# A change to a kernel

A Trainium2 kernel in raw Bass. Each change is traced through the code before it is run; then its result is given, and at the end why.

## The inputs

The reference program's inputs, by name, type and shape:

~~~text
L0_attn_x: float32 [16, 512, 128]
L0_attn_Wq: float32 [128, 128]
L0_attn_bq: float32 [128]
L0_attn_Wk: float32 [128, 128]
L0_attn_bk: float32 [128]
L0_attn_Wv: float32 [128, 128]
L0_attn_bv: float32 [128]
L0_attn_Wo: float32 [128, 128]
L0_attn_bo: float32 [128]
L0_attn_orf: float32 [32, 8]
L0_ffn_gate_W: float32 [128, 8]
L0_ffn_gate_b: float32 [8]
L0_ffn_W1: float32 [8, 128, 512]
L0_ffn_b1: float32 [8, 512]
L0_ffn_W2: float32 [8, 512, 128]
L0_ffn_b2: float32 [8, 128]
L0_c: float32 [16, 128]
L0_wmod: float32 [128, 768]
~~~

## The kernel

This version passes the check below. Parts that the changes do not touch are left out, as marked.

~~~python
from contextlib import ExitStack
import numpy as np
import concourse.bass as bass
from concourse import mybir
F32 = mybir.dt.float32
BF16 = mybir.dt.bfloat16
I32 = mybir.dt.int32
ACT = mybir.ActivationFunctionType
ALU = mybir.AluOpType
AX = mybir.AxisListType
B, L, D = 16, 512, 128
NH, DH, M = 16, 8, 32
E, DFF = 8, 512
P = 128
LT = L // P
NT = B * LT
NC = NH * M // P
CW = D // NC
FC = DFF // P
NBLK = NT + E
U = 8
R4 = 4
PITCH = NT * P + P
PADROW = E * PITCH
H2, X2, GT, ID, PW = 0, D, 2 * D, 3 * D, 3 * D + 8
NOROW = 1 << 20
FEPS = 1e-6
LNEPS = 1e-5
GMIN = 0.25
WB2, WB1 = DFF, DFF + D
WB = WB1 + FC
KP = P + 2
ROWS = 4
GA, SB, CB, GB = range(ROWS)
W_KA, W_KB, W_QA, W_QB, W_V, W_O = (i * P for i in range(6))
W_ORF = 6 * P
W_GATE = W_ORF + 2 * P
W_BIAS = W_GATE + CW
W_CT = W_BIAS + 4
W_END = W_CT + B
C_ID, C_MASK, C_TRI, C_NORM = 0, P, 2 * P, 3 * P
C_PREF = C_NORM + 2 * P
C_LIST = C_PREF + E
C_BLK = C_LIST + E
C_NUM = C_BLK + NBLK
C_PAD = C_NUM + LT
C_END = C_PAD + 1
R_BV, R_BO, R_GB = 0, D, 2 * D
R_END = R_GB + E
class Batch:
    def __init__(self, i, r):
        self.i, self.r = i, r
        self.v, self.half, self.par = 2 * i + r, i + r // 2, r % 2
    def __add__(self, n):
        return Batch(self.i, self.r + n)
def over_batches(eng, batch):
    batch(Batch(0, 0), first=True)
    batch(Batch(0, 1), second=True)
    batch(Batch(0, 2))
    with eng.Fori(1, B // 2 - 2) as i:
        batch(Batch(i, 1))
        batch(Batch(i, 2))
    batch(Batch(B // 2 - 2, 1))
    batch(Batch(B // 2 - 2, 2), ahead=False)
    batch(Batch(B // 2 - 1, 1), ahead=False, last=True)
class Steps:
    def __init__(self, eng, sem, base):
        self.eng, self.sem, self.base, self.n = eng, sem, base, 0
    def mark(self, instruction):
        instruction.then_inc(self.sem, 1)
        self.n += 1
    def wait(self):
        self.eng.wait_ge(self.sem, self.base + self.n)
def build(nc, x, weights, consts, rows, wmod, firsts, w2, out):
    lists = nc.dram_tensor("experts_lists", [PADROW + P, PW], F32).ap()
    mods = nc.dram_tensor("modulation_rows", [B, ROWS * D], F32).ap()
    with ExitStack() as ctx:
        def sb(name, shape, dt=F32):
            return ctx.enter_context(nc.sbuf_tensor(name, shape, dt))
        def pb(name):
            return ctx.enter_context(nc.psum_tensor(name, [P, 512], F32))
        def sem(name):
            return ctx.enter_context(nc.semaphore(name))
# ... lines 84 to 86 left out
        csb = sb("csb", [P, C_END])
# ... lines 88 to 91 left out
        ones32 = sb("ones32", [P, CW])
# ... lines 93 to 121 left out
        oT = sb("oT", [P, L])
        wo = sb("wo", [P, D])
        bog = sb("bog", [P, D])
        pay = [sb(f"pay{n}", [P, LT, PW]) for n in range(2)]
# ... lines 126 to 128 left out
        ones_bf = sb("ones_bf", [P, P], BF16)
# ... lines 130 to 133 left out
        seen = sb("seen", [P, E], BF16)
# ... lines 135 to 139 left out
        cnt_i = sb("cnt_i", [P, E], I32)
        cnt_b = sb("cnt_b", [P, E], I32)
        nblk = sb("nblk", [P, E])
        endblk = sb("endblk", [P, E])
        blk_ge = sb("blk_ge", [P, NBLK, E])
        blk_f = sb("blk_f", [P, NBLK])
        blk_r = sb("blk_r", [P, NBLK])
        blk_e = sb("blk_e", [P, NBLK], I32)
        blk_row = sb("blk_row", [P, NBLK], I32)
        xin = [sb(f"xin{u}", [P, PW]) for u in range(U)]
        xT = [sb(f"xT{u}", [P, P]) for u in range(2)]
        firsts_c = [sb(f"firsts_c{u}", [P, WB]) for u in range(R4)]
        g = [qf[:, u, :] for u in range(R4)]
        yb = [sb(f"yb{u}", [P, D]) for u in range(R4)]
        ids = [sb(f"ids{u}", [P, 1], I32) for u in range(R4)]
        F = [pb("ps_feat0"), pb("ps_feat1")]
        KV, G = pb("ps_kv"), pb("ps_den")
        H, I = pb("ps_out"), pb("ps_gate")
        PJ = [pb("ps_proj0"), pb("ps_proj1")]
        HID = [F[0], F[1], KV, G]
        XT = [H, I]
        Y = PJ
        ident = csb[:, C_ID:C_ID + P]
        mask = csb[:, C_MASK:C_MASK + P]
# ... lines 164 to 208 left out
        s_oT = sem("oT_ready")
# ... lines 210 to 220 left out
        s_lgT = sem("gateT_ready")
        s_lgt = sem("gate_transposed")
# ... lines 223 to 225 left out
        s_seen = sem("seen_updated")
        s_slot = sem("slots_ready")
        s_scat = [sem("rows_scattered_even"), sem("rows_scattered_odd")]
        s_end = sem("table_step")
        s_cnt = sem("count_product")
        s_cnti = sem("counts_ready")
        s_blk = sem("block_table_ready")
        s_xin = [sem(f"block_in{u}") for u in range(U)]
        s_bt = sem("block_transposed")
        s_bT = sem("block_T_ready")
# ... lines 236 to 238 left out
        s_y = sem("result_product")
        s_yb = sem("result_ready")
        s_yst = sem("result_step")
        s_yout = [sem(f"result_out{u}") for u in range(R4)]
        block = ctx.enter_context(nc.Block())
        def apart(eng):
            eng.wait_ge(s_w, 16)
        def snapped(eng, value):
            return value if isinstance(value, int) else eng.snap(value)
        @block.sync
        def _(sp):
# ... lines 250 to 265 left out
            with sp.Fori(1, B // 2) as i:
                for parity in range(2):
                    sp.wait_ge(s_x[parity], 16 * i)
                    load_x(2 * i + parity, parity)
            sp.dma_start(firsts_sb[:], firsts).then_inc(s_w1, 16)
            sp.dma_start(w2sb[:, :].rearrange("p (e c d) -> p e c d", e=E, c=FC),
                         w2.rearrange("e (c p) d -> p e c d", p=P)).then_inc(s_w2, 16)
            sp.wait_ge(s_pset, 5)
            sp.dma_start(lists[PADROW:PADROW + P, :], padding[:]).then_inc(s_pad, 16)
            sp.wait_ge(s_cnti, 1)
            for e in range(E):
                count = sp.value_load(cnt_i[0:1, e:e + 1], min_val=0, max_val=NT * P)
                sp.dma_start(lists[bass.ds(count + e * PITCH, P), :], padding[:]).then_inc(s_pad, 16)
            def load_block(k, u):
                row = sp.value_load(blk_row[0:1, bass.ds(k, 1)], min_val=0, max_val=PADROW)
                sp.dma_start(xin[u][:], lists[bass.ds(row, P), :]).then_inc(s_xin[u], 16)
            for n in range(2):
                sp.wait_ge(s_scat[n], 16 * LT * B // 2)
            sp.wait_ge(s_pad, 16 * (E + 1))
            sp.wait_ge(s_blk, 1)
            for u in range(U):
                load_block(u, u)
            with sp.Fori(0, NBLK // U - 1) as i:
                for u in range(U):
                    sp.wait_ge(s_yb, i * U + (u + 1))
                    load_block(i * U + (U + u), u)
        @block.gpsimd
        def _(pool):
            g_ = nc.gpsimd
            g_.memset(mhalf[:], -0.5).then_inc(s_pset, 1)
            g_.memset(padding[:], 0.0).then_inc(s_pset, 1)
            for n in range(2):
                g_.memset(pay[n][:, :, ID:PW], 0.0).then_inc(s_pset, 1)
            def rstd(b, which):
                ve, out_, ready, done = ((ve1, rstd1, s_var1, s_rstd1), (ve2, rstd2, s_var2, s_rstd2))[which]
                pool.wait_ge(ready, b.v + 1)
                g_.tensor_tensor(out_[:], ve[:], mhalf[:], ALU.pow).then_inc(done, 1)
# ... lines 303 to 318 left out
            def experts_input(b):
                h2 = pay[b.par][:, :, H2:H2 + D]
                apart(pool)
                pool.wait_ge(s_xn2, b.v + 1)
                g_.tensor_tensor(h2, xn2[:], modb[:, bass.ds(b.v, 1), CB, :].to_broadcast([P, LT, D]), ALU.mult)\
                    .then_inc(s_h2m, 1)
                apart(pool)
                pool.wait_ge(s_h2m, b.v + 1)
                g_.tensor_tensor(h2, h2, modb[:, bass.ds(b.v, 1), SB, :].to_broadcast([P, LT, D]), ALU.add)\
                    .then_inc(s_h2, 1)
            def scatter(b):
                value = snapped(pool, b.v + 1)
                apart(pool)
                pool.wait_ge(s_slot, value)
                pool.wait_ge(s_gb, value)
                for t in range(LT):
                    g_.indirect_dma_start(out=lists, in_=pay[b.par][:, t, :], in_offset=None,
                                          out_offset=bass.IndirectOffsetOnAxis(ap=slot[b.par][:, t:t + 1], axis=0))\
                        .then_inc(s_scat[b.par], 16)
            def batch(b, first=False, second=False, last=False, ahead=True):
                if first:
                    pool.wait_ge(s_r, 16)
                    pool.wait_ge(s_mb, 16)
                gated(b, first)
                if not first:
                    rstd(b + -1, 1)
                    experts_input(b + -1)
                if not first and not second:
                    scatter(b + -2)
                if ahead:
                    rstd(b + 2, 0)
            rstd(Batch(0, 0), 0)
            rstd(Batch(0, 1), 0)
            over_batches(pool, batch)
            end = Batch(0, B)
            rstd(end + -1, 1)
            experts_input(end + -1)
            scatter(end + -2)
            scatter(end + -1)
            rows_out = out.rearrange("b l d -> (b l) d")
            last_row = pool.to_reg(B * L - 1)
            def store(k, u):
                value = pool.to_reg(2 * k + 2)
                apart(pool)
                pool.wait_ge(s_yst, value)
                y = yb[u % R4]
                g_.tensor_tensor(y[:], y[:], xin[u][:, X2:X2 + D], ALU.add).then_inc(s_yb, 1)
                value = pool.to_reg(k + 1)
                apart(pool)
                pool.wait_ge(s_yb, value)
                g_.indirect_dma_start(out=rows_out, in_=yb[u % R4][:], in_offset=None,
                                      out_offset=bass.IndirectOffsetOnAxis(ap=ids[u % R4][:, 0:1], axis=0),
                                      bounds_check=last_row, oob_is_err=False).then_inc(s_yout[u % R4], 16)
            with pool.Fori(0, NBLK // U) as i:
                for u in range(U):
                    store(i * U + u, u)
            for u in range(R4):
                pool.wait_ge(s_yout[u], 16 * NBLK // R4)
        @block.scalar
        def _(act):
            a = nc.scalar
            act.wait_ge(s_w, 16)
            a.activation(silu[:, 0, :], wsb[:, W_CT:W_CT + B], ACT.Exp, scale=-1.0).then_inc(s_silue, 1)
            def squares(b, i):
# ... lines 383 to 385 left out
            def values(b, i):
                a.activation(stack[i][0:64, :], PJ[i % 2][0:64, :], ACT.Identity,
                             bias=wsb[0:64, W_BIAS + i:W_BIAS + i + 1]).then_inc(s_qv, 1)
            def feature(b, j):
                act.wait_ge(s_feat, 2 * NC * b.v + j + 1)
                src = F[j % 2][:, :]
                if j < LT:
                    dst, src = kf[:, j, :, 0:P], src.rearrange("p (c m) -> p c m", c=NC)
                else:
                    dst = qf[:, j - LT, :]
                a.activation(dst, src, ACT.Exp).then_inc(s_exp, 1)
            def h2T_copy(b):
                act.wait_ge(s_h2t, b.v + 1)
                a.activation(h2T[:], I[:], ACT.Copy).then_inc(s_h2T, 1)
            def gate_rows(b):
                if not (isinstance(b.half, int) and b.half == 0):
                    value = snapped(act, 16 * LT * b.half)
                    apart(act)
                    act.wait_ge(s_scat[b.par], value)
                a.activation(pay[b.par][:, :, GT:GT + D],
                             modb[:, bass.ds(b.v, 1), GB, :].to_broadcast([P, LT, D]), ACT.Copy).then_inc(s_gb, 1)
# ... lines 407 to 431 left out
                    values(Batch(0, 0), n)
            over_batches(act, batch)
            end = Batch(0, B)
            h2T_copy(end + -1)
            gate_rows(end + -1)
            def copy_xT(k, u):
                act.wait_ge(s_bt, k + 1)
                a.activation(xT[u % 2][:], XT[u % 2][:, 0:P], ACT.Copy).then_inc(s_bT, 1)
            def turn(i, last=False):
                for u in range(U):
                    if not (last and u == U - 1):
                        copy_xT(i * U + (u + 1), u + 1)
                    act.wait_ge(s_hid, i * U + (u + 1))
                    for c in range(FC):
                        ins = a.activation(g[u % R4][:, c * P:(c + 1) * P], HID[u % R4][:, c * P:(c + 1) * P],
                                           ACT.Gelu, bias=firsts_c[u % R4][:, WB1 + c:WB1 + c + 1])
                    ins.then_inc(s_gelu, 1)
            act.wait_ge(s_blk, 1)
            copy_xT(0, 0)
            with act.Fori(0, NBLK // U - 1) as i:
                turn(i)
            turn(NBLK // U - 1, last=True)
        @block.vector
        def _(dve):
# ... lines 456 to 518 left out
            def normalise(b, which, first=False):
                mv, rstd, xn, rdy, done = ((mv1, rstd1, xn1, s_rstd1, s_xn1), (mv2, rstd2, xn2, s_rstd2, s_xn2))[which]
                dve.wait_ge(rdy, b.v + 1)
                if not first:
                    dve.wait_ge(s_h2m if which else s_t1, b.v)
                for t in range(LT):
                    ins = v.tensor_scalar(xn[:, t, :], ln_row(b, which, t), mv[:, t, 0:1], rstd[:, t:t + 1],
                                          ALU.subtract, ALU.mult)
                ins.then_inc(done, 1)
# ... lines 528 to 531 left out
            def values(b, i):
                dve.wait_ge(s_proj, 5 * b.v + i + 1)
                v.tensor_scalar(stack[i][0:64, :], PJ[i % 2][0:64, :], wsb[0:64, W_BIAS + i:W_BIAS + i + 1], None,
                                ALU.add).then_inc(s_kval, 1)
# ... lines 536 to 549 left out
            def attention(b):
# ... lines 551 to 553 left out
                dve.wait_ge(s_num, b.v + 1)
                v.scalar_tensor_tensor(out=oT[:], in0=KV[:], scalar=kveps[:, 0:1], in1=rden[:],
                                       op0=ALU.add, op1=ALU.mult).then_inc(s_oT, 1)
            def residual(b):
                dve.wait_ge(s_op, b.v + 1)
                dve.wait_ge(s_xb, b.v + 1)
                if not (isinstance(b.half, int) and b.half == 0):
                    dve.wait_ge(s_scat[b.par], 16 * LT * b.half)
                v.tensor_tensor(pay[b.par][:, :, X2:X2 + D], H[:, :].rearrange("p (t d) -> p t d", t=LT),
                                xall[:, bass.ds(b.v * LT, LT), :], ALU.add).then_inc(s_x2, 1)
            def second_stats(b):
                value = snapped(dve, b.v + 1)
                apart(dve)
                dve.wait_ge(s_x2, value)
                stats(b, 1)
            def gateT(b):
                dve.wait_ge(s_lg, b.v + 1)
                v.tensor_copy(lgT[:], I[:, 0:P]).then_inc(s_lgT, 1)
# ... lines 572 to 588 left out
            def slots(b):
# ... lines 590 to 597 left out
                s.mark(v.tensor_tensor(rk[:], rk[:], oh[:], ALU.mult))
                s.wait()
                v.tensor_scalar(num[:], num[:], float(L), None, ALU.add)
                s.mark(v.tensor_reduce(out=slot_f[:], in_=rk[:], op=ALU.add, axis=AX.X))
                s.wait()
                v.tensor_copy(slot[b.par][:], slot_f[:]).then_inc(s_slot, 1)
            def batch(b, first=False, second=False, last=False, ahead=True):
                v_values(b)
                if not last:
                    normalise(b + 1, 0)
                if not first and not second:
                    experts(b + -2)
                if not first:
                    residual(b + -1)
                if not first:
                    second_stats(b + -1)
                if not last:
                    modulate(b + 1)
                if not first:
                    normalise(b + -1, 1, first=second)
                kv_values(b, first)
                if not first and not second:
                    slots(b + -2)
                if not last:
                    values(b + 1, 0)
                    values(b + 1, 1)
                if ahead:
                    first_stats(b + 2)
                attention(b)
                if not first:
                    gateT(b + -1)
# ... lines 629 to 635 left out
            values(start, 1)
            dve.wait_ge(s_r, 16)
            over_batches(dve, batch)
            experts(end + -2)
            residual(end + -1)
            second_stats(end + -1)
            normalise(end + -1, 1)
            slots(end + -2)
            gateT(end + -1)
            experts(end + -1)
            slots(end + -1)
            s = Steps(dve, s_end, 0)
            dve.wait_ge(s_cnt, 1)
            v.tensor_copy(cnt_i[:], F[0][:, 0:E]).then_inc(s_cnti, 1)
            s.mark(v.tensor_scalar(nblk[:], F[0][:, 0:E], float(P - 1), None, ALU.add))
            s.wait()
            s.mark(v.tensor_copy(cnt_b[:], nblk[:]))
            s.wait()
            s.mark(v.tensor_scalar(cnt_b[:], cnt_b[:], P.bit_length() - 1, None, ALU.arith_shift_right))
            s.wait()
            s.mark(v.tensor_copy(nblk[:], cnt_b[:]))
            s.wait()
            s.mark(v.tensor_tensor_scan(out=endblk[:], data0=ones32[:, 0:E], data1=nblk[:], initial=0.0,
                                        op0=ALU.mult, op1=ALU.add))
            s.wait()
            numbers = csb[:, C_BLK:C_BLK + NBLK]
            s.mark(v.tensor_tensor(blk_ge[:], numbers.unsqueeze(2).to_broadcast([P, NBLK, E]),
                                   endblk[:, :].unsqueeze(1).to_broadcast([P, NBLK, E]), ALU.is_ge))
            s.wait()
            s.mark(v.tensor_reduce(out=blk_f[:], in_=blk_ge[:], op=ALU.add, axis=AX.X))
            s.wait()
            s.mark(v.tensor_tensor(blk_ge[:], blk_ge[:], nblk[:, :].unsqueeze(1).to_broadcast([P, NBLK, E]), ALU.mult))
            s.wait()
            s.mark(v.tensor_reduce(out=blk_r[:], in_=blk_ge[:], op=ALU.add, axis=AX.X))
            s.wait()
            s.mark(v.scalar_tensor_tensor(out=blk_r[:], in0=blk_r[:], scalar=-1.0, in1=numbers,
                                          op0=ALU.mult, op1=ALU.add))
            s.wait()
            s.mark(v.scalar_tensor_tensor(out=blk_r[:], in0=blk_f[:], scalar=float(PITCH // P), in1=blk_r[:],
                                          op0=ALU.mult, op1=ALU.add))
            s.wait()
            v.tensor_scalar(blk_f[:], blk_f[:], float(E - 1), None, ALU.min)
            s.mark(v.tensor_scalar(blk_r[:], blk_r[:], float(P), float(PADROW), ALU.mult, ALU.min))
            s.wait()
            v.tensor_copy(blk_e[:], blk_f[:])
            v.tensor_copy(blk_row[:], blk_r[:]).then_inc(s_blk, 1)
            dve.wait_ge(s_blk, 1)
            dve.wait_ge(s_w1, 16)
            def expert_of(k):
                return dve.value_load(blk_e[0:1, bass.ds(k, 1)], min_val=0, max_val=E - 1)
            def copy_firsts(i, u):
                k = i * U + u
                e = expert_of(k)
                if not (isinstance(k, int) and k < R4):
                    apart(dve)
                    dve.wait_ge(s_yst, 2 * k - (2 * R4 - 1))
                v.tensor_copy(firsts_c[u % R4][:], firsts_sb[:, bass.ds(e * WB, WB)]).then_inc(s_fc, 1)
            def gated_result(i, u):
                k = i * U + u
                y, ring = yb[u % R4], u % R4
                dve.wait_ge(s_y, k + 1)
                if not (isinstance(k, int) and k < R4):
                    dve.wait_ge(s_yout[ring], 16 * (i * (U // R4) + u // R4))
                v.tensor_tensor(y[:], Y[u % 2][:, 0:D], firsts_c[ring][:, WB2:WB2 + D], ALU.add).then_inc(s_yst, 1)
                v.tensor_copy(ids[ring][:], xin[u % U][:, ID:ID + 1].bitcast(I32))
                dve.wait_ge(s_yst, 2 * k + 1)
                v.tensor_tensor(y[:], y[:], xin[u % U][:, GT:GT + D], ALU.mult).then_inc(s_yst, 1)
            def turn(i, first=False, last=False):
                for u in range(U):
                    if not (first and u < 2):
                        gated_result(i, u - 2)
                    if not (last and u >= U - 2):
                        copy_firsts(i, u + 2)
            copy_firsts(0, 0)
            copy_firsts(0, 1)
            turn(0, first=True)
            with dve.Fori(1, NBLK // U - 1) as i:
                turn(i)
            turn(NBLK // U - 1, last=True)
            for u in range(2):
                gated_result(NBLK // U - 1, U - 2 + u)
        @block.tensor
        def _(pe):
            mm, tr = nc.tensor.matmul, nc.tensor.transpose
# ... lines 720 to 796 left out
                    ins = mm(KV[c * CW:(c + 1) * CW, :], kvm[:, c * CW:(c + 1) * CW], qf[:, c, :],
                             start=True, stop=True)
                ins.then_inc(s_num, 1)
            def out_project(b, last=False):
                pe.wait_ge(s_oT, b.v + 1)
                pe.wait_ge(s_wo, b.v + 1)
                if not last:
                    pe.wait_ge(s_hT, b.v + 2)
                for t in range(LT):
                    ins = mm(H[:, t * P:(t + 1) * P], oT[:, t * P:(t + 1) * P], wo[:], start=True, stop=True)
                ins.then_inc(s_op, 1)
            def transpose_h2(b, first=False):
                pe.wait_ge(s_h2, b.v + 1)
                if not first:
                    pe.wait_ge(s_slot, b.v)
                for t in range(LT):
                    ins = tr(I[:, t * P:(t + 1) * P], pay[b.par][:, t, H2:H2 + D], ident)
                ins.then_inc(s_h2t, 1)
            def gate(b):
                pe.wait_ge(s_h2T, b.v + 1)
                for t in range(LT):
                    ins = mm(I[t * CW:(t + 1) * CW, 0:P], wsb[:, W_GATE:W_GATE + CW], h2T[:, t * P:(t + 1) * P],
                             start=True, stop=True)
                ins.then_inc(s_lg, 1)
            def gate_transpose(b):
                pe.wait_ge(s_lgT, b.v + 1)
                tr(I[:, P:2 * P], lgT[:], ident).then_inc(s_lgt, 1)
            def rank(b, first=False):
                pe.wait_ge(s_oh, b.v + 1)
                if not first:
                    pe.wait_ge(s_seen, b.v)
                out_ = I[:, 2 * P:2 * P + LT * E].rearrange("p (t e) -> p t e", t=LT)
                mm(out_, tri[:], oh[:], start=True, stop=False)
                for t in range(1, LT):
                    mm(out_[:, t:LT, :], ones_bf[:], oh[:, 0:LT - t, :], start=False, stop=False)
                mm(out_, ones_bf[:], seen[:, :].unsqueeze(1).to_broadcast([P, LT, E]), start=False, stop=True)\
                    .then_inc(s_rank, 1)
            def batch(b, first=False, second=False, last=False, ahead=True):
                feature(b, 0, first)
                feature(b, 1, first)
                project(b, 4)
                if not first and not second:
                    gate_transpose(b + -2)
                if not first:
                    out_project(b + -1)
# ... lines 842 to 845 left out
                kv_product(b, first)
                if not first and not second:
                    rank(b + -2, first=isinstance(b.v, int) and b.v == 2)
                feature(b, LT + 2)
                feature(b, LT + 3)
                if not last:
                    project(b + 1, 0)
# ... lines 853 to 868 left out
            for i in range(4):
                project(start, i, first=True)
            over_batches(pe, batch)
            gate_transpose(end + -2)
            out_project(end + -1, last=True)
            rank(end + -2)
            transpose_h2(end + -1)
            gate(end + -1)
            gate_transpose(end + -1)
            rank(end + -1)
            pe.wait_ge(s_seen, B)
            mm(F[0][:, 0:E], ones_bf[:], seen[:], start=True, stop=True).then_inc(s_cnt, 1)
            pe.wait_ge(s_blk, 1)
            pe.wait_ge(s_w2, 16)
            def transpose_block(k, u, loads):
                pe.wait_ge(s_xin[u % U], 16 * loads)
                tr(XT[u % 2][:, 0:P], xin[u % U][:, H2:H2 + D], ident).then_inc(s_bt, 1)
            def hidden(k, u):
                pe.wait_ge(s_fc, k + 1)
                pe.wait_ge(s_bT, k + 1)
                for c in range(FC):
                    ins = mm(HID[u % R4][:, c * P:(c + 1) * P], firsts_c[u % R4][:, c * P:(c + 1) * P], xT[u % 2][:],
                             start=True, stop=True)
                ins.then_inc(s_hid, 1)
# ... lines 893 to 898 left out
                    ins = mm(Y[u % 2][:, 0:D], g[u % R4][:, c * P:(c + 1) * P], w2sb[:, bass.ds(e * DFF + c * D, D)],
                             start=(c == 0), stop=(c == FC - 1))
                ins.then_inc(s_y, 1)
            def turn(i, first=False, last=False):
                for u in range(U):
                    k = i * U + u
                    if not (last and u == U - 1):
                        transpose_block(k + 1, u + 1, i + 1 + (u + 1) // U)
                    hidden(k, u)
                    if not (first and u < 2):
                        second(k - 2, (u - 2) % U, early=first and u < 4)
            transpose_block(0, 0, 1)
            turn(0, first=True)
            with pe.Fori(1, NBLK // U - 1) as i:
                turn(i)
            turn(NBLK // U - 1, last=True)
            for u in range(2):
# ... lines 916 to 918 left out
_OUT = (B, L, D)
def _constants():
# ... lines 921 to 927 left out
        c[64 + r, C_NORM + head * M:C_NORM + (head + 1) * M] = -1.0 / (2.0 * DH ** 0.5)
    c[:, C_PREF:C_PREF + E] = np.arange(E, 0, -1)
    c[:, C_LIST:C_LIST + E] = np.arange(E) * PITCH
    c[:, C_BLK:C_BLK + NBLK] = np.arange(NBLK)
    c[:, C_NUM:C_NUM + LT] = p[:, None] * LT + np.arange(LT)
    c[:, C_PAD] = NOROW + p
    return c
def kernel(L0_attn_x, L0_attn_Wq, L0_attn_bq, L0_attn_Wk, L0_attn_bk, L0_attn_Wv, L0_attn_bv, L0_attn_Wo,
           L0_attn_bo, L0_attn_orf, L0_ffn_gate_W, L0_ffn_gate_b, L0_ffn_W1, L0_ffn_b1, L0_ffn_W2, L0_ffn_b2,
           L0_c, L0_wmod):
# ... lines 938 to 962 left out
    ins = {"x": a(L0_attn_x), "weights": w, "consts": _constants(), "rows": rows, "wmod": a(L0_wmod),
           "firsts": firsts.reshape(P, E * WB),
           "w2": a(L0_ffn_W2)}
    nc = bacc.Bacc("TRN2", target_bir_lowering=False, num_devices=1)
    arrays = {f"in_{n}": np.ascontiguousarray(v) for n, v in ins.items()}
    aps = [nc.dram_tensor(n, v.shape, mybir.dt.from_np(v.dtype), kind="ExternalInput").ap()
           for n, v in arrays.items()]
    out = nc.dram_tensor("out", _OUT, F32, kind="ExternalOutput").ap()
# ... lines 971 to 974 left out
~~~

## The check

Each version is built for the chip and then run in the instruction-level simulator with its race detector on. The run must end, and the outputs must be finite and agree with the reference within bounds. A version can fail by a data race, a semaphore race, a deadlock, NaN or inf, wrong values, a read of memory that it has not written, or a refusal by the build. The simulator fills memory that was never written with NaN and refuses most reads of bytes that still belong to an earlier tile.

## Change 1, to the kernel above

~~~diff
--- before.py
+++ after.py
@@ -20,6 +20,8 @@
 NBLK = NT + E
 U = 8
 R4 = 4
+KNOWN = B - 3
+EARLY = (KNOWN * L - E * (P - 1) + P - 1) // P // U * U
 PITCH = NT * P + P
 PADROW = E * PITCH
 H2, X2, GT, ID, PW = 0, D, 2 * D, 3 * D, 3 * D + 8
@@ -41,10 +43,10 @@
 C_ID, C_MASK, C_TRI, C_NORM = 0, P, 2 * P, 3 * P
 C_PREF = C_NORM + 2 * P
 C_LIST = C_PREF + E
-C_BLK = C_LIST + E
-C_NUM = C_BLK + NBLK
+C_NUM = C_LIST + E
 C_PAD = C_NUM + LT
-C_END = C_PAD + 1
+C_P = C_PAD + 1
+C_END = C_P + 1
 R_BV, R_BO, R_GB = 0, D, 2 * D
 R_END = R_GB + E
 class Batch:
@@ -141,23 +143,24 @@
         cnt_b = sb("cnt_b", [P, E], I32)
         nblk = sb("nblk", [P, E])
         endblk = sb("endblk", [P, E])
-        blk_ge = sb("blk_ge", [P, NBLK, E])
-        blk_f = sb("blk_f", [P, NBLK])
-        blk_r = sb("blk_r", [P, NBLK])
+        done = sb("done", [P, E + 1])
+        jump = sb("jump", [P, E])
+        tab = sb("tab", [P, 2])
+        tmp = sb("tmp", [P, 2, E])
         blk_e = sb("blk_e", [P, NBLK], I32)
         blk_row = sb("blk_row", [P, NBLK], I32)
         xin = [sb(f"xin{u}", [P, PW]) for u in range(U)]
         xT = [sb(f"xT{u}", [P, P]) for u in range(2)]
         firsts_c = [sb(f"firsts_c{u}", [P, WB]) for u in range(R4)]
         g = [qf[:, u, :] for u in range(R4)]
-        yb = [sb(f"yb{u}", [P, D]) for u in range(R4)]
-        ids = [sb(f"ids{u}", [P, 1], I32) for u in range(R4)]
+        yb = [sb(f"yb{u}", [P, D]) for u in range(U)]
+        ids = [sb(f"ids{u}", [P, 1], I32) for u in range(U)]
         F = [pb("ps_feat0"), pb("ps_feat1")]
         KV, G = pb("ps_kv"), pb("ps_den")
         H, I = pb("ps_out"), pb("ps_gate")
         PJ = [pb("ps_proj0"), pb("ps_proj1")]
         HID = [F[0], F[1], KV, G]
-        XT = [H, I]
+        XT = H
         Y = PJ
         ident = csb[:, C_ID:C_ID + P]
         mask = csb[:, C_MASK:C_MASK + P]
@@ -228,6 +231,8 @@
         s_scat = [sem("rows_scattered_even"), sem("rows_scattered_odd")]
         s_end = sem("table_step")
         s_cnt = sem("count_product")
+        s_tab = sem("table_columns")
+        s_tabT = sem("table_transposed")
         s_cnti = sem("counts_ready")
         s_blk = sem("block_table_ready")
         s_xin = [sem(f"block_in{u}") for u in range(U)]
@@ -239,7 +244,7 @@
         s_y = sem("result_product")
         s_yb = sem("result_ready")
         s_yst = sem("result_step")
-        s_yout = [sem(f"result_out{u}") for u in range(R4)]
+        s_yout = [sem(f"result_out{u}") for u in range(U)]
         block = ctx.enter_context(nc.Block())
         def apart(eng):
             eng.wait_ge(s_w, 16)
@@ -272,23 +277,29 @@
                          w2.rearrange("e (c p) d -> p e c d", p=P)).then_inc(s_w2, 16)
             sp.wait_ge(s_pset, 5)
             sp.dma_start(lists[PADROW:PADROW + P, :], padding[:]).then_inc(s_pad, 16)
+            def load_block(k, u):
+                row = sp.value_load(blk_row[0:1, bass.ds(k, 1)], min_val=0, max_val=PADROW)
+                sp.dma_start(xin[u][:], lists[bass.ds(row, P), :]).then_inc(s_xin[u], 16)
+            def load_turns(start, stop):
+                with sp.Fori(start, stop) as i:
+                    for u in range(U):
+                        sp.wait_ge(s_yb, i * U + (u + 1))
+                        load_block(i * U + (U + u), u)
+            for n in range(2):
+                sp.wait_ge(s_scat[n], 16 * LT * ((KNOWN + 1 - n) // 2))
+            sp.wait_ge(s_blk, 1)
+            for u in range(U):
+                load_block(u, u)
+            load_turns(0, EARLY // U - 1)
             sp.wait_ge(s_cnti, 1)
             for e in range(E):
                 count = sp.value_load(cnt_i[0:1, e:e + 1], min_val=0, max_val=NT * P)
                 sp.dma_start(lists[bass.ds(count + e * PITCH, P), :], padding[:]).then_inc(s_pad, 16)
-            def load_block(k, u):
-                row = sp.value_load(blk_row[0:1, bass.ds(k, 1)], min_val=0, max_val=PADROW)
-                sp.dma_start(xin[u][:], lists[bass.ds(row, P), :]).then_inc(s_xin[u], 16)
             for n in range(2):
                 sp.wait_ge(s_scat[n], 16 * LT * B // 2)
             sp.wait_ge(s_pad, 16 * (E + 1))
-            sp.wait_ge(s_blk, 1)
-            for u in range(U):
-                load_block(u, u)
-            with sp.Fori(0, NBLK // U - 1) as i:
-                for u in range(U):
-                    sp.wait_ge(s_yb, i * U + (u + 1))
-                    load_block(i * U + (U + u), u)
+            sp.wait_ge(s_blk, 2)
+            load_turns(EARLY // U - 1, NBLK // U - 1)
         @block.gpsimd
         def _(pool):
             g_ = nc.gpsimd
@@ -326,12 +337,12 @@
                 pool.wait_ge(s_h2m, b.v + 1)
                 g_.tensor_tensor(h2, h2, modb[:, bass.ds(b.v, 1), SB, :].to_broadcast([P, LT, D]), ALU.add)\
                     .then_inc(s_h2, 1)
-            def scatter(b):
+            def scatter(b, tiles=range(LT)):
                 value = snapped(pool, b.v + 1)
                 apart(pool)
                 pool.wait_ge(s_slot, value)
                 pool.wait_ge(s_gb, value)
-                for t in range(LT):
+                for t in tiles:
                     g_.indirect_dma_start(out=lists, in_=pay[b.par][:, t, :], in_offset=None,
                                           out_offset=bass.IndirectOffsetOnAxis(ap=slot[b.par][:, t:t + 1], axis=0))\
                         .then_inc(s_scat[b.par], 16)
@@ -351,29 +362,28 @@
             rstd(Batch(0, 1), 0)
             over_batches(pool, batch)
             end = Batch(0, B)
-            rstd(end + -1, 1)
-            experts_input(end + -1)
             scatter(end + -2)
-            scatter(end + -1)
             rows_out = out.rearrange("b l d -> (b l) d")
             last_row = pool.to_reg(B * L - 1)
             def store(k, u):
-                value = pool.to_reg(2 * k + 2)
-                apart(pool)
-                pool.wait_ge(s_yst, value)
-                y = yb[u % R4]
-                g_.tensor_tensor(y[:], y[:], xin[u][:, X2:X2 + D], ALU.add).then_inc(s_yb, 1)
                 value = pool.to_reg(k + 1)
                 apart(pool)
                 pool.wait_ge(s_yb, value)
-                g_.indirect_dma_start(out=rows_out, in_=yb[u % R4][:], in_offset=None,
-                                      out_offset=bass.IndirectOffsetOnAxis(ap=ids[u % R4][:, 0:1], axis=0),
-                                      bounds_check=last_row, oob_is_err=False).then_inc(s_yout[u % R4], 16)
-            with pool.Fori(0, NBLK // U) as i:
+                g_.indirect_dma_start(out=rows_out, in_=yb[u][:], in_offset=None,
+                                      out_offset=bass.IndirectOffsetOnAxis(ap=ids[u][:, 0:1], axis=0),
+                                      bounds_check=last_row, oob_is_err=False).then_inc(s_yout[u], 16)
+            between = {1: lambda: rstd(end + -1, 1), 3: lambda: experts_input(end + -1)}
+            for t in range(LT):
+                between[U - 1 + t] = lambda t=t: scatter(end + -1, [t])
+            for k in range(2 * U):
+                store(k, k % U)
+                if k in between:
+                    between[k]()
+            with pool.Fori(2, NBLK // U) as i:
                 for u in range(U):
                     store(i * U + u, u)
-            for u in range(R4):
-                pool.wait_ge(s_yout[u], 16 * NBLK // R4)
+            for u in range(U):
+                pool.wait_ge(s_yout[u], 16 * NBLK // U)
         @block.scalar
         def _(act):
             a = nc.scalar
@@ -432,12 +442,10 @@
                     values(Batch(0, 0), n)
             over_batches(act, batch)
             end = Batch(0, B)
-            h2T_copy(end + -1)
-            gate_rows(end + -1)
             def copy_xT(k, u):
                 act.wait_ge(s_bt, k + 1)
-                a.activation(xT[u % 2][:], XT[u % 2][:, 0:P], ACT.Copy).then_inc(s_bT, 1)
-            def turn(i, last=False):
+                a.activation(xT[u % 2][:], XT[:, 0:P], ACT.Copy).then_inc(s_bT, 1)
+            def turn(i, last=False, between={}):
                 for u in range(U):
                     if not (last and u == U - 1):
                         copy_xT(i * U + (u + 1), u + 1)
@@ -446,9 +454,11 @@
                         ins = a.activation(g[u % R4][:, c * P:(c + 1) * P], HID[u % R4][:, c * P:(c + 1) * P],
                                            ACT.Gelu, bias=firsts_c[u % R4][:, WB1 + c:WB1 + c + 1])
                     ins.then_inc(s_gelu, 1)
-            act.wait_ge(s_blk, 1)
+                    for step in between.get(u, []):
+                        step()
             copy_xT(0, 0)
-            with act.Fori(0, NBLK // U - 1) as i:
+            turn(0, between={6: [lambda: h2T_copy(end + -1), lambda: gate_rows(end + -1)]})
+            with act.Fori(1, NBLK // U - 1) as i:
                 turn(i)
             turn(NBLK // U - 1, last=True)
         @block.vector
@@ -554,12 +564,12 @@
                 dve.wait_ge(s_num, b.v + 1)
                 v.scalar_tensor_tensor(out=oT[:], in0=KV[:], scalar=kveps[:, 0:1], in1=rden[:],
                                        op0=ALU.add, op1=ALU.mult).then_inc(s_oT, 1)
-            def residual(b):
+            def residual(b, bank=H):
                 dve.wait_ge(s_op, b.v + 1)
                 dve.wait_ge(s_xb, b.v + 1)
                 if not (isinstance(b.half, int) and b.half == 0):
                     dve.wait_ge(s_scat[b.par], 16 * LT * b.half)
-                v.tensor_tensor(pay[b.par][:, :, X2:X2 + D], H[:, :].rearrange("p (t d) -> p t d", t=LT),
+                v.tensor_tensor(pay[b.par][:, :, X2:X2 + D], bank[:, :].rearrange("p (t d) -> p t d", t=LT),
                                 xall[:, bass.ds(b.v * LT, LT), :], ALU.add).then_inc(s_x2, 1)
             def second_stats(b):
                 value = snapped(dve, b.v + 1)
@@ -601,10 +611,68 @@
                 s.mark(v.tensor_reduce(out=slot_f[:], in_=rk[:], op=ALU.add, axis=AX.X))
                 s.wait()
                 v.tensor_copy(slot[b.par][:], slot_f[:]).then_inc(s_slot, 1)
+            def table(part):
+                s = Steps(dve, s_end, steps[0])
+                counts = I[:, 2 * P + LT * E:2 * P + LT * E + E]
+                dve.wait_ge(s_cnt, part + 1)
+                if part == 0:
+                    s.mark(v.tensor_copy(cnt_b[:], counts))
+                else:
+                    v.tensor_copy(cnt_i[:], counts).then_inc(s_cnti, 1)
+                    s.mark(v.tensor_scalar(nblk[:], counts, float(P - 1), None, ALU.add))
+                    s.wait()
+                    s.mark(v.tensor_copy(cnt_b[:], nblk[:]))
+                s.wait()
+                s.mark(v.tensor_scalar(cnt_b[:], cnt_b[:], P.bit_length() - 1, None, ALU.arith_shift_right))
+                s.wait()
+                s.mark(v.tensor_copy(nblk[:], cnt_b[:]))
+                s.wait()
+                if part == 0:
+                    s.mark(v.memset(done[:], 0.0))
+                    s.wait()
+                s.mark(v.tensor_tensor(nblk[:], nblk[:], done[:, 0:E], ALU.subtract))
+                s.wait()
+                v.scalar_tensor_tensor(out=jump[:], in0=nblk[:], scalar=-1.0, in1=done[:, 1:E + 1],
+                                       op0=ALU.mult, op1=ALU.add)
+                s.mark(v.tensor_tensor_scan(out=endblk[:], data0=ones32[:, 0:E], data1=nblk[:], initial=0.0,
+                                            op0=ALU.mult, op1=ALU.add))
+                s.wait()
+                s.mark(v.tensor_tensor(jump[:], jump[:], done[:, 0:E], ALU.subtract))
+                s.wait()
+                s.mark(v.tensor_scalar(jump[:], jump[:], float(PITCH // P), None, ALU.add))
+                s.wait()
+                number = csb[:, C_P:C_P + 1]
+                v.scalar_tensor_tensor(out=tmp[:, 0, :], in0=endblk[:], scalar=number, in1=ones32[:, 0:E],
+                                       op0=ALU.is_le, op1=ALU.mult, accum_out=tab[:, 0:1])
+                s.mark(v.scalar_tensor_tensor(out=tmp[:, 1, :], in0=endblk[:], scalar=number, in1=jump[:],
+                                              op0=ALU.is_le, op1=ALU.mult, accum_out=tab[:, 1:2]))
+                s.wait()
+                v.tensor_scalar(tab[:, 0:1], tab[:, 0:1], float(E - 1), None, ALU.min)
+                s.mark(v.tensor_scalar(tab[:, 1:2], tab[:, 1:2], number, done[:, 0:1], ALU.add, ALU.add))
+                s.wait()
+                v.tensor_scalar(tab[:, 1:2], tab[:, 1:2], float(P), float(PADROW), ALU.mult, ALU.min)\
+                    .then_inc(s_tab, 1)
+                if part == 0:
+                    s.mark(v.tensor_scalar(endblk[:], endblk[:], float(EARLY), None, ALU.min))
+                    dve.wait_ge(s_tab, 1)
+                    s.wait()
+                    v.tensor_copy(done[:, 0:1], endblk[:, 0:1])
+                    s.mark(v.tensor_tensor(done[:, 1:E], endblk[:, 1:E], endblk[:, 0:E - 1], ALU.subtract))
+                    s.wait()
+                steps[0] += s.n
+            def table_rows(part):
+                at, n = (0, EARLY) if part == 0 else (EARLY, NBLK - EARLY)
+                dve.wait_ge(s_tabT, part + 1)
+                v.tensor_copy(blk_e[0:1, at:at + n], I[0:1, 0:n])
+                v.tensor_copy(blk_row[0:1, at:at + n], I[0:1, P:P + n]).then_inc(s_blk, 1)
+                dve.wait_ge(s_blk, part + 1)
+            steps = [0]
             def batch(b, first=False, second=False, last=False, ahead=True):
                 v_values(b)
                 if not last:
                     normalise(b + 1, 0)
+                if last:
+                    table(0)
                 if not first and not second:
                     experts(b + -2)
                 if not first:
@@ -616,6 +684,8 @@
                 if not first:
                     normalise(b + -1, 1, first=second)
                 kv_values(b, first)
+                if last:
+                    table_rows(0)
                 if not first and not second:
                     slots(b + -2)
                 if not last:
@@ -636,50 +706,6 @@
             values(start, 1)
             dve.wait_ge(s_r, 16)
             over_batches(dve, batch)
-            experts(end + -2)
-            residual(end + -1)
-            second_stats(end + -1)
-            normalise(end + -1, 1)
-            slots(end + -2)
-            gateT(end + -1)
-            experts(end + -1)
-            slots(end + -1)
-            s = Steps(dve, s_end, 0)
-            dve.wait_ge(s_cnt, 1)
-            v.tensor_copy(cnt_i[:], F[0][:, 0:E]).then_inc(s_cnti, 1)
-            s.mark(v.tensor_scalar(nblk[:], F[0][:, 0:E], float(P - 1), None, ALU.add))
-            s.wait()
-            s.mark(v.tensor_copy(cnt_b[:], nblk[:]))
-            s.wait()
-            s.mark(v.tensor_scalar(cnt_b[:], cnt_b[:], P.bit_length() - 1, None, ALU.arith_shift_right))
-            s.wait()
-            s.mark(v.tensor_copy(nblk[:], cnt_b[:]))
-            s.wait()
-            s.mark(v.tensor_tensor_scan(out=endblk[:], data0=ones32[:, 0:E], data1=nblk[:], initial=0.0,
-                                        op0=ALU.mult, op1=ALU.add))
-            s.wait()
-            numbers = csb[:, C_BLK:C_BLK + NBLK]
-            s.mark(v.tensor_tensor(blk_ge[:], numbers.unsqueeze(2).to_broadcast([P, NBLK, E]),
-                                   endblk[:, :].unsqueeze(1).to_broadcast([P, NBLK, E]), ALU.is_ge))
-            s.wait()
-            s.mark(v.tensor_reduce(out=blk_f[:], in_=blk_ge[:], op=ALU.add, axis=AX.X))
-            s.wait()
-            s.mark(v.tensor_tensor(blk_ge[:], blk_ge[:], nblk[:, :].unsqueeze(1).to_broadcast([P, NBLK, E]), ALU.mult))
-            s.wait()
-            s.mark(v.tensor_reduce(out=blk_r[:], in_=blk_ge[:], op=ALU.add, axis=AX.X))
-            s.wait()
-            s.mark(v.scalar_tensor_tensor(out=blk_r[:], in0=blk_r[:], scalar=-1.0, in1=numbers,
-                                          op0=ALU.mult, op1=ALU.add))
-            s.wait()
-            s.mark(v.scalar_tensor_tensor(out=blk_r[:], in0=blk_f[:], scalar=float(PITCH // P), in1=blk_r[:],
-                                          op0=ALU.mult, op1=ALU.add))
-            s.wait()
-            v.tensor_scalar(blk_f[:], blk_f[:], float(E - 1), None, ALU.min)
-            s.mark(v.tensor_scalar(blk_r[:], blk_r[:], float(P), float(PADROW), ALU.mult, ALU.min))
-            s.wait()
-            v.tensor_copy(blk_e[:], blk_f[:])
-            v.tensor_copy(blk_row[:], blk_r[:]).then_inc(s_blk, 1)
-            dve.wait_ge(s_blk, 1)
             dve.wait_ge(s_w1, 16)
             def expert_of(k):
                 return dve.value_load(blk_e[0:1, bass.ds(k, 1)], min_val=0, max_val=E - 1)
@@ -690,30 +716,45 @@
                     apart(dve)
                     dve.wait_ge(s_yst, 2 * k - (2 * R4 - 1))
                 v.tensor_copy(firsts_c[u % R4][:], firsts_sb[:, bass.ds(e * WB, WB)]).then_inc(s_fc, 1)
-            def gated_result(i, u):
+            def result(i, u):
                 k = i * U + u
-                y, ring = yb[u % R4], u % R4
+                y, token = yb[u % U], ids[u % U]
                 dve.wait_ge(s_y, k + 1)
-                if not (isinstance(k, int) and k < R4):
-                    dve.wait_ge(s_yout[ring], 16 * (i * (U // R4) + u // R4))
-                v.tensor_tensor(y[:], Y[u % 2][:, 0:D], firsts_c[ring][:, WB2:WB2 + D], ALU.add).then_inc(s_yst, 1)
-                v.tensor_copy(ids[ring][:], xin[u % U][:, ID:ID + 1].bitcast(I32))
+                if not (isinstance(k, int) and k < U):
+                    dve.wait_ge(s_yout[u % U], 16 * (i + u // U))
+                v.tensor_tensor(y[:], Y[u % 2][:, 0:D], firsts_c[u % R4][:, WB2:WB2 + D], ALU.add).then_inc(s_yst, 1)
+                v.tensor_copy(token[:], xin[u % U][:, ID:ID + 1].bitcast(I32))
                 dve.wait_ge(s_yst, 2 * k + 1)
                 v.tensor_tensor(y[:], y[:], xin[u % U][:, GT:GT + D], ALU.mult).then_inc(s_yst, 1)
-            def turn(i, first=False, last=False):
+                dve.wait_ge(s_yst, 2 * k + 2)
+                v.tensor_tensor(y[:], y[:], xin[u % U][:, X2:X2 + D], ALU.add).then_inc(s_yb, 1)
+            def turn(i, first=False, last=False, between={}):
                 for u in range(U):
                     if not (first and u < 2):
-                        gated_result(i, u - 2)
+                        result(i, u - 2)
                     if not (last and u >= U - 2):
                         copy_firsts(i, u + 2)
+                    for step in between.get(u, []):
+                        step()
             copy_firsts(0, 0)
             copy_firsts(0, 1)
-            turn(0, first=True)
-            with dve.Fori(1, NBLK // U - 1) as i:
+            turn(0, first=True, between={
+                0: [lambda: experts(end + -2)],
+                1: [lambda: slots(end + -2)],
+                2: [lambda: residual(end + -1, bank=I)],
+                3: [lambda: second_stats(end + -1)],
+                5: [lambda: normalise(end + -1, 1)],
+                7: [lambda: gateT(end + -1)]})
+            turn(1, between={
+                0: [lambda: experts(end + -1)],
+                1: [lambda: slots(end + -1)],
+                3: [lambda: table(1)],
+                5: [lambda: table_rows(1)]})
+            with dve.Fori(2, NBLK // U - 1) as i:
                 turn(i)
             turn(NBLK // U - 1, last=True)
             for u in range(2):
-                gated_result(NBLK // U - 1, U - 2 + u)
+                result(NBLK // U - 1, U - 2 + u)
         @block.tensor
         def _(pe):
             mm, tr = nc.tensor.matmul, nc.tensor.transpose
@@ -797,13 +838,15 @@
                     ins = mm(KV[c * CW:(c + 1) * CW, :], kvm[:, c * CW:(c + 1) * CW], qf[:, c, :],
                              start=True, stop=True)
                 ins.then_inc(s_num, 1)
-            def out_project(b, last=False):
+            def out_project(b, last=False, bank=H):
                 pe.wait_ge(s_oT, b.v + 1)
                 pe.wait_ge(s_wo, b.v + 1)
-                if not last:
+                if last:
+                    pe.wait_ge(s_slot, B - 1)
+                else:
                     pe.wait_ge(s_hT, b.v + 2)
                 for t in range(LT):
-                    ins = mm(H[:, t * P:(t + 1) * P], oT[:, t * P:(t + 1) * P], wo[:], start=True, stop=True)
+                    ins = mm(bank[:, t * P:(t + 1) * P], oT[:, t * P:(t + 1) * P], wo[:], start=True, stop=True)
                 ins.then_inc(s_op, 1)
             def transpose_h2(b, first=False):
                 pe.wait_ge(s_h2, b.v + 1)
@@ -831,10 +874,22 @@
                     mm(out_[:, t:LT, :], ones_bf[:], oh[:, 0:LT - t, :], start=False, stop=False)
                 mm(out_, ones_bf[:], seen[:, :].unsqueeze(1).to_broadcast([P, LT, E]), start=False, stop=True)\
                     .then_inc(s_rank, 1)
+            def count(part):
+                pe.wait_ge(s_seen, B if part else KNOWN)
+                mm(I[:, 2 * P + LT * E:2 * P + LT * E + E], ones_bf[:], seen[:], start=True, stop=True)\
+                    .then_inc(s_cnt, 1)
+            def table_transpose(part):
+                pe.wait_ge(s_tab, part + 1)
+                for n in range(2):
+                    ins = tr(I[0:1, n * P:(n + 1) * P], tab[:, n:n + 1], ident)
+                ins.then_inc(s_tabT, 1)
             def batch(b, first=False, second=False, last=False, ahead=True):
                 feature(b, 0, first)
                 feature(b, 1, first)
                 project(b, 4)
+                if last:
+                    pe.wait_ge(s_lgT, KNOWN + 1)
+                    count(0)
                 if not first and not second:
                     gate_transpose(b + -2)
                 if not first:
@@ -846,6 +901,8 @@
                 kv_product(b, first)
                 if not first and not second:
                     rank(b + -2, first=isinstance(b.v, int) and b.v == 2)
+                if last:
+                    table_transpose(0)
                 feature(b, LT + 2)
                 feature(b, LT + 3)
                 if not last:
@@ -869,20 +926,11 @@
             for i in range(4):
                 project(start, i, first=True)
             over_batches(pe, batch)
-            gate_transpose(end + -2)
-            out_project(end + -1, last=True)
-            rank(end + -2)
-            transpose_h2(end + -1)
-            gate(end + -1)
-            gate_transpose(end + -1)
-            rank(end + -1)
-            pe.wait_ge(s_seen, B)
-            mm(F[0][:, 0:E], ones_bf[:], seen[:], start=True, stop=True).then_inc(s_cnt, 1)
             pe.wait_ge(s_blk, 1)
             pe.wait_ge(s_w2, 16)
             def transpose_block(k, u, loads):
                 pe.wait_ge(s_xin[u % U], 16 * loads)
-                tr(XT[u % 2][:, 0:P], xin[u % U][:, H2:H2 + D], ident).then_inc(s_bt, 1)
+                tr(XT[:, 0:P], xin[u % U][:, H2:H2 + D], ident).then_inc(s_bt, 1)
             def hidden(k, u):
                 pe.wait_ge(s_fc, k + 1)
                 pe.wait_ge(s_bT, k + 1)
@@ -899,17 +947,32 @@
                     ins = mm(Y[u % 2][:, 0:D], g[u % R4][:, c * P:(c + 1) * P], w2sb[:, bass.ds(e * DFF + c * D, D)],
                              start=(c == 0), stop=(c == FC - 1))
                 ins.then_inc(s_y, 1)
-            def turn(i, first=False, last=False):
+            def turn(i, first=False, last=False, between={}):
                 for u in range(U):
                     k = i * U + u
+                    if first and u == 2:
+                        pe.wait_ge(s_oT, B)
+                    hidden(k, u)
                     if not (last and u == U - 1):
                         transpose_block(k + 1, u + 1, i + 1 + (u + 1) // U)
-                    hidden(k, u)
                     if not (first and u < 2):
                         second(k - 2, (u - 2) % U, early=first and u < 4)
+                    for step in between.get(u, []):
+                        step()
             transpose_block(0, 0, 1)
-            turn(0, first=True)
-            with pe.Fori(1, NBLK // U - 1) as i:
+            turn(0, first=True, between={
+                0: [lambda: gate_transpose(end + -2)],
+                1: [lambda: rank(end + -2)],
+                2: [lambda: out_project(end + -1, last=True, bank=I)],
+                6: [lambda: transpose_h2(end + -1)],
+                7: [lambda: gate(end + -1)]})
+            turn(1, between={
+                0: [lambda: gate_transpose(end + -1)],
+                1: [lambda: rank(end + -1)],
+                2: [lambda: count(1)],
+                4: [lambda: table_transpose(1)]})
+            pe.wait_ge(s_blk, 2)
+            with pe.Fori(2, NBLK // U - 1) as i:
                 turn(i)
             turn(NBLK // U - 1, last=True)
             for u in range(2):
@@ -928,9 +991,9 @@
         c[64 + r, C_NORM + head * M:C_NORM + (head + 1) * M] = -1.0 / (2.0 * DH ** 0.5)
     c[:, C_PREF:C_PREF + E] = np.arange(E, 0, -1)
     c[:, C_LIST:C_LIST + E] = np.arange(E) * PITCH
-    c[:, C_BLK:C_BLK + NBLK] = np.arange(NBLK)
     c[:, C_NUM:C_NUM + LT] = p[:, None] * LT + np.arange(LT)
     c[:, C_PAD] = NOROW + p
+    c[:, C_P] = p
     return c
 def kernel(L0_attn_x, L0_attn_Wq, L0_attn_bq, L0_attn_Wk, L0_attn_bk, L0_attn_Wv, L0_attn_bv, L0_attn_Wo,
            L0_attn_bo, L0_attn_orf, L0_ffn_gate_W, L0_ffn_gate_b, L0_ffn_W1, L0_ffn_b1, L0_ffn_W2, L0_ffn_b2,
~~~

### Trace

1. Hunks in order.
- Constants: `KNOWN` = 13; `EARLY` = (6656 − 1016 + 127) // 128 // 8 * 8 = 45 // 8 * 8 = 40. `C_BLK` goes, `C_P` comes.
- Buffers: `done`, `jump`, `tab`, `tmp` new; `yb`, `ids`, `s_yout` grow to 8; `XT` is bank `H` alone; `s_tab`, `s_tabT` new.
- Sync: blocks 0..39 load after `s_blk` ≥ 1 and partial `s_scat`; padding and blocks 40..71 later.
- Pool: the `X2` add leaves `store`; batch 15's steps go between stores.
- Scalar: `act.wait_ge(s_blk, 1)` removed; `h2T_copy(15)`, `gate_rows(15)` after u = 6.
- Vector: `table`, `table_rows`, `result`; tail steps move into turns 0 and 1.
- Tensor: `count`, `table_transpose`, `out_project` into `I`; `hidden` before `transpose_block`.

2. Do enough full blocks exist? 6656 rows over 8 experts leave at most 1016 in partial blocks, so at least 45 are full; 40 ≤ 45. `count(0)` waits `s_seen` ≥ 13. `experts(13)` follows `table(0)`, which waits `s_cnt` ≥ 1, so `seen` still holds batches 0..12 if `experts` or `slots` updates it; those lines are left out.

3. Table arithmetic, part 0: `done` = 0, `jump[e]` = 65 − `nblk[e]`, the row of block p is (p + Σ jump over finished experts)·128, which is expert·`PITCH` plus the offset. Part 1: the jump is 65 − nblk[e] + done[e+1] − done[e], plus `done[0]`; the sum telescopes to 65·e + done[e] + offset. `done[:, E]` stays 0 from the memset; spare blocks clamp at `PADROW`. Part 1 has 32 blocks; the remainder is at most 72 − 40 = 32. Apart from `counts`, read behind `s_cnt`, each read in `table` follows `s.wait()` on a later-issued mark or `s_tab`; the Trainium skill, "PSUM — Partial Sum Buffer", gives the Vector queue as strict FIFO. `number` and `done[:, 0:1]` are both fp32.

4. Early scatter waits on Sync: n = 0 gives 64·7 = 448 (batches 0, 2, ..., 12); n = 1 gives 64·6 = 384 (batches 1, ..., 11). The next even scatter is `scatter(end + -2)`, batch 14, waiting `s_slot` ≥ 15. `slots(14)` now sits in Vector turn 0, u = 1, and needs `rank(14)` in Tensor turn 0, after `transpose_block(0)` waited `s_xin[0]`; the load comes after Sync's wait, so 448 is closed.

5. The odd one: can batch 13's increments meet the 384 wait? `scatter(13)` runs in Pool's batch 15 after `s_slot` ≥ 14. `slots(13)` runs right after `table_rows(0)`, with no dependence on Sync. Sync reaches the wait after loading x for batch 15, `s_pset` and a DMA issue. The question becomes whether `scatter(13)` is issued only after 384 was reached. `gate_rows(13)` waits `s_scat[1]` ≥ 64·6 = 384 (`half` = 6) before `s_gb` reaches 14, and `scatter(13)` waits `s_gb` ≥ 14. So the value passes exactly 384 with batch 11 complete before any increment of batch 13; the wait cannot be met by a mix.

6. Early loads against scatters of batches 13..15 into `lists`: the loaded rows are full blocks below each count; later scatters write slots at or above it. The bytes differ. Whether the detector resolves an indirect DMA's rows is not in the printed lines. Padding writes start at the final count, also above the early blocks, and late loads wait `s_pad` ≥ 144, `s_scat` ≥ 512, `s_blk` ≥ 2.

7. Bank `I` in batch 15. `count(0)` waits `s_lgT` ≥ 14, so `gateT(13)` has read `I`, and `slots(12)` precedes it on Vector. Tensor then issues `gate_transpose(13)`: `pe.wait_ge(s_lgT, 14)`, already met, and `tr(I[:, P:2 * P], lgT[:], ident)`. Vector's `table(0)` waits `s_cnt` ≥ 1 and runs `v.tensor_copy(cnt_b[:], counts)`, reading `I[:, 288:296]`. Does anything order this read with the transpose? `s_cnt` comes from the matmul before the transpose; the transpose waits on nothing Vector does after `gateT(13)`. No line between `count(0)` and `gate_transpose(b + -2)` holds a wait besides `s_lgT`. Both cover all 128 partitions of one bank. The same skill page states that two engines on one bank × quadrant collide even at disjoint columns. The bytes differ (128..255 against 288..295), yet the pair is unordered on every schedule: a PSUM bank conflict.

8. Is such a pair tolerated elsewhere in the old code? In the old order `gateT` reads, then `gate_transpose` waits `s_lgT`; `rank` waits `s_oh`; `transpose_h2` waits `s_slot`; each write to `I` follows the last read. The new wait `s_lgT, KNOWN + 1` guards the write of `count(0)` but nothing guards its reader.

9. `table_transpose(0)` follows `rank(13)`, writing `I[0:1, 0:256]`. `rank(13)` waits `s_oh` ≥ 14, after `experts(13)` read `I`. `slots(13)` follows `table_rows(0)`, which waits `s_tabT`, so its read follows the transpose. The transpose takes `tab[:, n:n + 1]` as [128, 1] into [1, 128] fp32, a legal shape. `transpose_h2(14)` waits `s_slot` ≥ 14, after `table_rows(0)`.

10. Turn 0, bank `I`: `gate_transpose(14)` waits `s_lgT` ≥ 15; `rank(14)` waits `s_oh`; `out_project(15)` waits `s_slot` ≥ 15; `transpose_h2(15)` waits `s_h2` ≥ 16, downstream of `residual(15)`; `gate(15)` waits `s_h2T`. `count(1)` waits `s_seen` ≥ 16 only; whether `slots(15)` has finished reading `I` by then rests on left-out lines. `table_transpose(1)` waits `s_tab` ≥ 2.

11. Bank `H`: `hidden(k)` waits `s_bT` ≥ k + 1, so `copy_xT(k)` has read `H` before `transpose_block(k + 1)`. `transpose_block(0)` follows `s_blk` ≥ 1, which Vector raises after `residual(14)`. `HID[2]` = `KV` is guarded by `s_oT` ≥ 16 at u = 2. `copy_xT(k + 1)` overwrites `xT` of block k − 1 after `s_bt` ≥ k + 2, later than `hidden(k − 1)`. The removed `s_blk` wait on Scalar is implied by `s_bt` ≥ 1.

12. Cycles: Pool `rstd(15)` after `store(1)` needs `result(1)` (Vector u = 3, before `second_stats`, which then runs); `experts_input(15)` after `store(3)` needs `normalise` at u = 5, after `result(3)`. Tensor u = 6 waits `s_h2`; Vector reaches u = 5 needing `second(3)` from Tensor u = 5. Scalar u = 6 does `copy_xT(7)`, gelu 6, then `h2T_copy`; all are supplied by Tensor u = 6. `gate_rows(15)` waits 448, batch 13. `gateT(15)` at u = 7 needs `gate(15)` after `second(5)`. `scatter(15)` after `store(7)` needs `slots(15)`, Vector turn 1 u = 1, after `result(7)`. `result(8)` waits `s_yout[0]` ≥ 16. Sync's `s_cnti` wait comes after block 39's load, long after `table(1)`. No cycle closes; final `s_yout` is 16·9 = 144.

13. Weighing: the counts, the table and the waits hold. Step 7's Vector read of `I` against `gate_transpose(13)` is unordered on every schedule and is met first, in batch 15. The `lists` accesses of step 6 and `count(1)` of step 10 are possible later faults of the same kind. The forecast is a data race as a PSUM bank conflict; a pass would need the detector to judge by bytes rather than banks.

Verdict before the run: it fails with a data race (chance of passing: 30 in 100).

### Result

The version failed with a data race.

~~~text
PsumBankConflict: PSUM bank conflict (core 0): DVE READ(ps_gate) and the earlier PE WRITE(ps_gate) both use PSUM bank 5, partitions 0-31, and nothing orders them: the earlier instruction is PE instruction #1258 and engine DVE is only synchronized with PE instructions through #1257.
Prior Instruction I-4756 :  PE Matmult wait:S[gateT_ready]>=14 out=[dt.float32@ps_gate_set+128:[[512, 128], [1, 128]]] in=[dt.float32@csb_set:[[662, 128], [1, 128]], dt.float32@lgT_set:[[128, 128], [1, 128]]] start_tensor_calc=True stop_tensor_calc=True is_transpose=True tile_size=(128, 128) tile_position=(0, 0)  update:S[gate_transposed]++1
Current Instruction I-2670 : DVE TensorCopy wait:S[count_product]>=1 out=[dt.int32@cnt_b_set:[[8, 128], [1, 8]]] in=[dt.float32@ps_gate_set+288:[[512, 128], [1, 8]]]  update:S[table_step]++1
~~~

## Trying a fix

Step 7 found it: PE #1258 is gate_transpose(13), I-2670 the DVE counts read. PE must wait for the first s_end increment. Likely the same slip, given step 10's left-out lines: count(1) may overtake slots(15)'s read, so it also waits s_slot ≥ 16.

~~~diff
--- before.py
+++ after.py
@@ -877,4 +877,6 @@
             def count(part):
                 pe.wait_ge(s_seen, B if part else KNOWN)
+                if part:
+                    pe.wait_ge(s_slot, B)
                 mm(I[:, 2 * P + LT * E:2 * P + LT * E + E], ones_bf[:], seen[:], start=True, stop=True)\
                     .then_inc(s_cnt, 1)
@@ -891,4 +893,5 @@
                     pe.wait_ge(s_lgT, KNOWN + 1)
                     count(0)
+                    pe.wait_ge(s_end, 1)
                 if not first and not second:
                     gate_transpose(b + -2)
~~~

The copy into cnt_b raises s_end to 1, so the transpose follows the bank read; later s_end increments follow that one on Vector. Neither wait closes a cycle: table(0) needs only count(0), and slots(15) needs rank(15), issued one step before count(1). The open risks are early loads from lists beside later scatters, and the left-out lines. The old padding writes already ran beside scatters, which favours a pass. Chance of passing: 77 in 100.

The patched version passed the check.

The run bears out that waiting for the first `s_end` increment cures the bank conflict. It gives up the overlap of Tensor's work after `count(0)` with Vector's read. `count(0)` after `gate_transpose(13)` would likely serve too. The `s_slot` wait guessed at left-out lines and was not tested alone. "needs only `count(0)`" is too strong: `v_values(15)`, whose lines are left out, precedes `table(0)`. The patched version was not run on a chip.

## Why change 1 failed

The deciding rule is in the Trainium skill, "PSUM — Partial Sum Buffer": two engines on one bank × quadrant collide even at disjoint columns. In the passing kernel the counts were read from `F[0]`, so no such reader of `I` stood beside this transpose. By that page a chip would be harmed if the two overlap: status 1004 and mostly wrong values for the reader (not run).

The trace in hindsight. Step 7 decided it. Steps 2, 8, 9 and 10 rested on left-out lines. The patched version keeps the `lists` accesses of step 6 unchanged, so the simulator accepts them; that settles nothing for the chip. It gives `count(1)` of step 10 a further wait, so its pass does not show whether `s_seen` ≥ 16 alone was enough.

To carry over. When a change adds a small matmul output to a PSUM bank already in use, check its reader against the next TensorE write to the same quadrants of that bank: the producer's semaphore does not cover that next write, and disjoint columns do not separate the two.
